# A change to a kernel

A Trainium2 kernel in raw Bass. Each change is traced through the code before it is run; then its result is given, and at the end why.

## The inputs

From the reference program:

~~~python
kernel_name = 'mk_sandwich_d1_jaxref_r4_050e3d'
_drawn_inputs = setup_inputs
def setup_inputs(seed: int=0):
    np.random.seed(seed)
    _w = jnp.asarray
    def _L0_attn_setup():
        import jax, jax.numpy as jnp
        import numpy as np
        H = 1024
        D = H // 4
        key = jax.random.key(seed)
        k1, k2, k3, k4, k5 = jax.random.split(key, 5)
        x = jax.random.normal(k1, (4, 1024, H), dtype=jnp.float32)
        s_in = 1.0 / np.sqrt(H)
        Wqkv = jax.random.normal(k2, (H, 3 * D), dtype=jnp.float32) * s_in
        bqkv = jax.random.normal(k3, (3 * D,), dtype=jnp.float32) * 0.01
        Wo = jax.random.normal(k4, (D, H), dtype=jnp.float32) * (1.0 / np.sqrt(D))
        bo = jax.random.normal(k5, (H,), dtype=jnp.float32) * 0.01
        return {'x': x, 'Wqkv': Wqkv, 'bqkv': bqkv, 'Wo': Wo, 'bo': bo}
    _L0_attn_in = _L0_attn_setup()
    def _L0_ffn_setup():
        import jax, jax.numpy as jnp
        import numpy as np
        D = 1024
        F = 2752
        B, S = (4, 512)
        key = jax.random.key(seed)
        k_x, k_g, k_u, k_d = jax.random.split(key, 4)
        scale = 0.02
        return {'x': jax.random.normal(k_x, (B, S, D), dtype=jnp.float32), 'W_gate': jax.random.normal(k_g, (F, D), dtype=jnp.float32) * scale, 'W_up': jax.random.normal(k_u, (F, D), dtype=jnp.float32) * scale, 'W_down': jax.random.normal(k_d, (D, F), dtype=jnp.float32) * scale}
    _L0_ffn_in = _L0_ffn_setup()
    _d = {'L0_attn_x': _L0_attn_in['x'], 'L0_attn_Wqkv': _L0_attn_in['Wqkv'], 'L0_attn_bqkv': _L0_attn_in['bqkv'], 'L0_attn_Wo': _L0_attn_in['Wo'], 'L0_attn_bo': _L0_attn_in['bo'], 'L0_ffn_W_gate': _L0_ffn_in['W_gate'], 'L0_ffn_W_up': _L0_ffn_in['W_up'], 'L0_ffn_W_down': _L0_ffn_in['W_down']}
    _x0 = _d['L0_attn_x']
    _d['L0_attn_x'] = jax.random.normal(jax.random.fold_in(jax.random.key(seed), 1), (1, 2048, 1024), dtype=_x0.dtype)
    del _x0
    return _d
def setup_inputs(seed=0):
    import zlib
    import numpy as np
    out = dict(_drawn_inputs(seed))
    spreads = {}
    factors = {}
    for name, (base, spread) in spreads.items():
        noise = np.random.default_rng([zlib.crc32(name.encode()), seed]).standard_normal(out[name].shape)
        drawn = base * np.exp(spread * noise) if base else spread * noise
        out[name] = jnp.asarray(drawn.astype(out[name].dtype))
    for name, factor in factors.items():
        out[name] = (out[name] * factor).astype(out[name].dtype)
    return out
~~~

## The kernel

This version passes the check below. Parts that the changes do not touch are left out, as marked.

~~~python
import concourse.bass as bass
from concourse import mybir
F32 = mybir.dt.float32
F32R = mybir.dt.float32r
ACT = mybir.ActivationFunctionType
ALU = mybir.AluOpType
AX = mybir.AxisListType
P = 128
S = 2048
C = 1024
D = 256
F = 2752
EPS = 1e-5
BANK = 512
KC = C // P
KD = D // P
WT = 3 * KD
TILES = S // P
BLOCK = 512
TPB = BLOCK // P
BLOCKS = S // BLOCK
FULL = F // P
REST = F - FULL * P
HALF = C // BANK
# ... lines 25 to 30 left out
KH = KC // 2
PASSES = 2
# ... lines 33 to 40 left out
LNT = TILES - TPB
A11, A12, A22, S1, S2, S3, S4 = range(7)
# ... lines 43 to 47 left out
T_OF = {1: TT3, 2: TT2, 3: TT1, 5: TT4}
Q_OF = {0: Q11, 4: Q21, 6: Q22}
DT_PLACE = (0, 2, 3, 1)
# ... lines 51 to 82 left out
def step_alloc(P_, s, x=0):
# ... lines 84 to 109 left out
SQ = 32
WGT = KP + 1 - EARLY
SUMS = 2 * TPB + 3
# ... lines 113 to 115 left out
def transformer_block(nc, x, xt, wqkv, bqk, bv, wo, bo, wffn, out):
    KB = 1024
    base = -(-nc.sbuf_base // 64) * 64
    def at(name, kb, shape, dt=F32):
        return nc.alloc_sbuf_tensor_at(name, [P] + shape, dt, offset=base + int(kb * KB))
# ... lines 121 to 123 left out
    xn_t = at("xn_t", 80, [2, KC, BLOCK], F32R)
    rows_first = at("rows_first", 0, [TPB, C])
    x_tile = at("x_tile", 16, [TPB, C])
    wqkv_raw = at("wqkv_raw", 48, [WT, KC, P])
    xt_f32 = at("xt_f32", 112, [KC, BLOCK])
# ... lines 129 to 133 left out
    wqk = at("wqk", 156, [2, KC, 2 * D], F32R)
    wv = at("wv", 188, [KC, 2, D], F32R)
# ... lines 136 to 147 left out
    xc = [at(f"xc{i}", 16 * i, [2, KH, BLOCK], F32R) for i in range(7)]
    xc_raw = [at(f"xc_raw{i}", 16 * i + 8, [KH, BLOCK]) for i in range(7)]
    last_w = at("last_w", 0, [2 * KP, 2, BLOCK], F32R)
    last_res = at("last_res", 88, [TPB, C])
    y_all = at("y_all", 112, [4, TPB, BANK])
# ... lines 153 to 157 left out
    gs = at("gs", 118, [4, BLOCK])
    hs = at("hs", 128, [8, BLOCK])
# ... lines 160 to 166 stand in the diff
    w_raw = at("w_raw", 160, [RING, BLOCK])
    slots = at("slots", 176, [SLOTS, 2, BLOCK], F32R)
# ... lines 169 to 184 left out
    neg_mean = tiny("neg_mean", [TPB])
    row_sum = tiny("row_sum", [1])
# ... lines 187 to 194 stand in the diff
    hsp_dram = nc.dram_tensor("hsp_dram", [PASSES, PRODS, KP, P, BLOCK], F32)
    stats_dram = nc.dram_tensor("stats_dram", [BLOCKS, 2, BLOCK], F32)
    sem = nc.alloc_semaphore
    class Norm:
        def __init__(self, name, places):
            self.places = places
            self.stats = tiny(name + "_stats", [places, 2, 6])
            self.moments = tiny(name + "_moments", [2, places])
            self.var_eps = tiny(name + "_var_eps", [places])
            self.rstd = tiny(name + "_rstd", [places])
# ... lines 205 to 209 left out
    norm_a = Norm("norm_a", 1)
    norm_l = Norm("norm_l", 1)
# ... lines 212 to 217 left out
    x_half_loaded = [sem(f"x_half_loaded{h}") for h in range(HALF)]
# ... lines 219 to 232 left out
    a_ready, a_copied, a_normed = sem("a_ready"), sem("a_copied"), sem("a_normed")
    x_res_loaded, x1_ready = sem("x_res_loaded"), sem("x1_ready")
    x1_stored, x1n_done = sem("x1_stored"), sem("x1n_done")
    cols_ready = sem("cols_ready")
    xq_ready, xq_evicted, xq_stored = sem("xq_ready"), sem("xq_evicted"), sem("xq_stored")
    xp_loaded, xs_done, xs_stored, t1_loaded = sem("xp_loaded"), sem("xs_done"), sem("xs_stored"), sem("t1_loaded")
    wdt_ready, wdt_stored = sem("wdt_ready"), sem("wdt_stored")
    wgt_stored = sem("wgt_stored")
    xc_loaded = [sem(f"xc_loaded{i}") for i in range(7)]
    s1_done, s2_done, s3_done, s4_done = sem("s1_done"), sem("s2_done"), sem("s3_done"), sem("s4_done")
    xc_high, a11_low, xc_low = sem("xc_high"), sem("a11_low"), sem("xc_low")
# ... lines 244 to 254 left out
    res_loaded = [sem(f"res_loaded{i}") for i in range(TPB)]
    last_res_loaded = sem("last_res_loaded")
    yn_done, y_summed, out_stored = sem("yn_done"), sem("y_summed"), sem("out_stored")
    def cols(i, width=P):
        return bass.ds(i * width, width) if type(i) is not int else slice(i * width, (i + 1) * width)
# ... lines 260 to 263 left out
    def source(n):
        P_, key = ORDER[n]
# ... lines 266 to 270 left out
        if j in T_OF:
            return tt[:, T_OF[j], :]
        return w_raw[:, 4 * pair_buffer(p) + Q_OF[j], :]
    def operand(n, part):
        if resident(ORDER[n]):
            return last_w[:, 2 * (ORDER[n][1][1] - (PRODS - 1) * KP) + ORDER[n][1][2], part, :]
        return slots[:, RING_OF[n] % SLOTS, part, :]
    def piece(tile, h, part=None):
# ... lines 279 to 284 stand in the diff
    def wait_xc_high(engine, P_, slot, h):
        engine.wait_ge(xc_high, 14 * P_ + 2 * XC_HIGH_ORDER.index(slot) + h + 1)
    def wait_xc_low(engine, P_, slot):
        if slot == A11:
            engine.wait_ge(a11_low, 2 * P_ + 2)
        else:
            engine.wait_ge(xc_low, 12 * P_ + 2 * XC_LOW_ORDER.index(slot) + 2)
    def wd_of(k):
        return wd_first[:] if k < EARLY else w_raw[:, 4 * (k % 2):4 * (k % 2) + 4, :]
    def x1_of(t):
        return x1n[:, t - (TILES - 2), :] if t >= TILES - 2 else x1_tile[t % 2][:]
# ... lines 296 to 305 left out
    with nc.Block() as block:
        @block.sync
        def _(sp):
            for h in range(HALF):
# ... lines 310 to 312 left out
            def load_rows(b, dst, loaded):
                rows = x[b * BLOCK:(b + 1) * BLOCK, :].rearrange("(p i) c -> p i c", i=TPB)
                sp.dma_start(dst[:], rows).then_inc(loaded, 16)
            def load_wqkv(m):
                sp.dma_start(wqkv_raw[:, m, :, :], wqkv[m]).then_inc(wqkv_loaded[m], 16)
            def store_stats(b):
                sp.wait_ge(norm_x.rstd_done, b * TPB + TPB)
                for part, stat in ((0, norm_x.moments[:, 0, :]), (1, norm_x.rstd[:, :])):
                    sp.dma_start(stats_dram[b, part, :].rearrange("(p i) -> p i", i=TPB),
                                 stat).then_inc(stats_stored, 16)
            def block_normed(b):
                sp.wait_ge(xt_normed, b * KC)
# ... lines 325 to 327 left out
            def load_transposed(b, h):
                k = cols(h, KC // 2)
# ... lines 330 to 336 left out
            def load_wd(k):
                for h in range(HALF):
# ... lines 339 to 362 left out
            for b in range(2, BLOCKS):
                if b == BLOCKS - 1:
# ... lines 365 to 370 left out
                if b < BLOCKS - 1:
# ... lines 372 to 376 left out
            block_normed(BLOCKS - 1)
# ... lines 378 to 386 left out
            def store_x1(t):
# ... lines 388 to 390 left out
                sp.dma_start(x1_dram[t * P:(t + 1) * P, :], x1_of(t)).then_inc(x1_stored, 16)
# ... lines 392 to 402 left out
                                 pair_quarters(p, h)).then_inc(w_loaded[buffer], 16)
            def store_sums(p):
                sp.wait_ge(t_ready, 4 * sum_rank(p) + 4)
                sp.dma_start(wgt_dram[:, p, :, :].rearrange("q p n -> p q n"), tt[:]).then_inc(wgt_stored, 16)
            def store_rest_sum():
                sp.wait_ge(rest_t_ready, 1)
                sp.dma_start(wrt_dram[:, :], w_raw[:, Q12, :]).then_inc(wgt_stored, 16)
            def store_cols(b):
                sp.wait_ge(cols_ready, TPB * b + TPB)
                if b > 0:
# ... lines 413 to 442 stand in the diff
            load_residual(1)
            store_wdt(EARLY)
# ... lines 445 to 453 stand in the diff
                k = EARLY + t - 1
# ... lines 455 to 466 left out
                if t == TILES - 1:
                    sp.wait_ge(pt_ready, 4 * TILES)
                    sp.dma_start(x_last[:], x[(TILES - 2) * P:TILES * P, :].rearrange(
                        "(i p) c -> p i c", i=2)).then_inc(x_res_loaded, 16)
                    sp.wait_ge(xs_stored, 64 * TPB)
                    sp.wait_ge(pv_ready, TILES)
# ... lines 473 to 482 stand in the diff
                if t == WGT + 2:
# ... lines 484 to 486 left out
            sp.wait_ge(wgt_stored, 48)
            load_pair(1)
            sp.wait_ge(a_copied, HALF * TILES)
            load_first_sum(S4)
            sp.wait_ge(w_low, pair_last(0, 0, T_OF) + 1)
            sp.dma_start(tt[:], wgt_dram[:, 1, :, :].rearrange("q p n -> p q n")).then_inc(t1_loaded, 16)
            def spill(P_, k):
                sp.wait_ge(s_done, 4 * KP * P_ + 4 * k + 4)
                if k < KP - 1:
                    sp.dma_start(hsp_dram[P_, :, k, :, :].rearrange("s p n -> p s n"),
# ... lines 497 to 504 left out
            def load_operand(n):
# ... lines 506 to 508 left out
                elif n == FIRST_DOWN[0]:
                    sp.wait_ge(w_low, pair_last(0, PAIRS - 2, range(PRODS)) + 1)
                elif n == FIRST_DOWN[0] + RING // 2:
                    sp.wait_ge(w_low, pair_last(0, PAIRS - 1, range(PRODS)) + 1)
                if key[0] == "r":
                    r = key[1]
                    part = wrt_dram[:, :] if r == 3 else wffn[0, :, r % 2 * BLOCK:(r % 2 + 1) * BLOCK]
                elif key[0] == "d":
                    i, k = key[1] // KP, key[1] % KP
                    kind, q = D_WEIGHT[i]
                    if key[2] == 0:
                        part = hsp_dram[P_, i, k, :, :]
                    elif kind == "q":
                        part = down_quarters(k, q // 2)[:, q % 2, :]
                    else:
                        part = wdt_dram[DT_PLACE[q], k, :, :]
                else:
                    p, j = key
                    if j in T_OF:
                        part = wgt_dram[T_OF[j], p, :, :]
                    else:
                        part = pair_quarters(p, Q_OF[j] // 2)[:, Q_OF[j] % 2, :]
# ... lines 531 to 551 stand in the diff
                    load_pair(p + 2)
                if p == 0:
                    store_x1(TILES - 2)
                    store_x1(TILES - 1)
                elif p + 1 < PAIRS:
                    store_sums(p + 1)
                i = late_tile(p, LATE_STORE)
                if i is not None:
                    for g in range(2):
                        store_late(i, g, res[:, 1, cols(g, BLOCK)].rearrange("p (k t) -> p k t", k=KH))
                i = late_tile(p, LATE_LOAD)
                if i is not None:
                    if i == 0:
                        sp.wait_ge(x1_stored, 16 * TILES)
                    sp.wait_ge(xq_stored, 32 * (LNT + i))
# ... lines 567 to 577 left out
            for n in range(FIRST_DOWN[0] + 10, ALLOCS):
                P_, key = ORDER[n]
                after = ORDER[n - lead] if n - lead >= FIRST_DOWN[0] else (0, None)
                if P_ == 0:
# ... lines 582 to 587 left out
                    if key == ("d", 20, 0):
                        sp.wait_ge(xq_stored, 32 * TILES)
# ... lines 590 to 593 left out
                    if key == ("d", 24, 0):
                        load_xc(1, A22, 1, 1)
                    if key == ("d", 26, 0):
                        load_xc(1, S2, 1, 0)
                    if key == ("d", 28, 0):
                        load_xc(1, S3, 0, 0)
                    if key == ("d", 30, 0):
                        load_xc(1, S4, 0, 1)
                    if key == ("d", 40, 0):
                        sp.wait_ge(wgt_stored, 16 * (PAIRS + 1))
                        for i in range(TPB):
                            load_res(0, 0, i, i)
                if P_ == 1:
# ... lines 607 to 632 left out
                    if key == ("d", 20, 0):
                        sp.wait_ge(slot_used, used(1, (MIXED, 6)))
                        sp.dma_start(last_res[:], x1_dram[S - BLOCK:S, :].rearrange(
# ... lines 636 to 642 left out
            for i in range(TPB):
                for h in range(HALF):
# ... lines 645 to 651 stand in the diff
            pool.memset(minus_half[:], -0.5)
            pool.memset(eps[:], EPS).then_inc(scalars_set, 1)
# ... lines 654 to 657 left out
            def rstd(norm, n, i):
                pool.wait_ge(norm.moments_done, n + 1)
                pool.tensor_tensor(norm.var_eps[:, i:i + 1], norm.moments[:, 1, i:i + 1], eps[:],
                                   ALU.add).then_inc(norm.eps_added, 1)
                pool.wait_ge(norm.eps_added, n + 1)
                pool.tensor_tensor(norm.rstd[:, i:i + 1], norm.var_eps[:, i:i + 1], minus_half[:],
                                   ALU.pow).then_inc(norm.rstd_done, 1)
            def sum_x1(t):
                pool.wait_ge(x_res_loaded, x_res_count(t))
                pool.wait_ge(a_normed, t + 1)
                pool.tensor_tensor(x1_of(t), x1_of(t), x_res_of(t), ALU.add).then_inc(x1_ready, 1)
            for n in range(2 * TPB):
                rstd(norm_x, n, n % TPB)
# ... lines 671 to 684 left out
            for b in range(1, BLOCKS - 1):
                for i in range(TPB):
                    rstd(norm_x, b * TPB + (TPB + i), i)
                pool.wait_ge(xt_low, (b + 1) * 2 * TPB)
                down_sums(b - 1)
            pool.wait_ge(xt_normed, (BLOCKS - 1) * KC)
# ... lines 691 to 696 left out
            def pair_sums(p, buffer=None, between=None):
# ... lines 698 to 703 left out
                if n > 0:
                    pool.wait_ge(wgt_stored, 16 * (n + (n > 1)))
# ... lines 706 to 708 left out
                if between is not None:
                    rstd(norm_a, between, 0)
                last_sum(p, raw, n)
            def three_sums(raw, n):
                pool.tensor_tensor(tt[:, TT1, :], w_raw[:, raw + Q12, :], w_raw[:, raw + Q11, :],
                                   ALU.subtract).then_inc(t_ready, 1)
                pool.tensor_tensor(tt[:, TT3, :], w_raw[:, raw + Q22, :], w_raw[:, raw + Q12, :],
                                   ALU.subtract).then_inc(t_ready, 1)
                pool.wait_ge(t_ready, 4 * n + 1)
                pool.tensor_tensor(tt[:, TT2, :], w_raw[:, raw + Q22, :], tt[:, TT1, :],
                                   ALU.subtract).then_inc(t_ready, 1)
            def last_sum(p, raw, n):
                if p > 1:
                    pool.wait_ge(w_low, pair_alloc(0, p - 1, 5) + 1)
                pool.wait_ge(t_ready, 4 * n + 3)
# ... lines 724 to 734 stand in the diff
                pool.tensor_tensor(a12, a12, a11, ALU.subtract).then_inc(xs_done, 1)
            def pool_low(n):
                pool.wait_ge(w_high, n + 1)
                pool.tensor_tensor(operand(n, LOW), source(n), operand(n, HIGH).bitcast(F32),
# ... lines 739 to 744 stand in the diff
                    rstd(norm_l, t - 3, 0)
                    pool.wait_ge(x1n_done, t - 2)
                if t > 2 and EARLY + t - 1 < KP:
                    down_sums(EARLY + t - 1)
                if t == WGT + 1:
                    pair_sums(1, pair_buffer(0))
# ... lines 751 to 771 stand in the diff
            def clear_rest(P_):
                if P_ == 0:
                    pool.wait_ge(slot_used, used(0, ("r", 1)))
                pool.memset(h_rest[0:REST, :, :], 0.0).then_inc(rest_cleared, 1)
            def hidden_sums(P_, k):
                n = 4 * KP * P_ + 4 * k
                if k < KP - 1:
                    a12, a22 = hs[:, HA12, :], hs[:, HA22, :]
                    pool.wait_ge(c11_done, P_ * (PAIRS // 2) + k + 1)
                    pool.wait_ge(h_done, h_count(P_, 2 * k + 1, 2))
                else:
                    a12, a22 = h_rest[:, 0, :], h_rest[:, 1, :]
# ... lines 784 to 787 left out
                pool.tensor_tensor(hs[:, HS1, :], hs[:, HA21, :], a22, ALU.add).then_inc(s_done, 1)
                pool.wait_ge(s_done, n + 1)
                pool.tensor_tensor(hs[:, HS2, :], a22, hs[:, HS3, :], ALU.subtract).then_inc(s_done, 1)
# ... lines 791 to 793 left out
                pool.tensor_tensor(hs[:, HS4, :], a12, hs[:, HS2, :], ALU.subtract).then_inc(s_done, 1)
            def sum_y(P_, T, i):
                n = 8 * P_ + 4 * T + i
                pool.wait_ge(yn_done, n + 1)
                if P_ == 1 and T == 1:
                    pool.wait_ge(last_res_loaded, 16)
                    rows = last_res[:, i, :]
                else:
                    place = (1, 2, 3, 1)[i] if T else i
                    count = (16, 32, 32, 32)[place] if P_ == 0 and T else 16
                    if P_ == 0 and T and i == 3:
# ... lines 805 to 811 stand in the diff
            def rstd_y(P_, T, i):
                rstd(norm_y, 8 * P_ + 4 * T + i, i)
            def out_block(P_, T):
                rstd_y(P_, T, 0)
                for i in range(1, TPB):
                    rstd_y(P_, T, i)
# ... lines 818 to 823 stand in the diff
            sum_x1(TILES - 1)
            for p in range(PAIRS):
# ... lines 826 to 829 left out
                if late_tile(p, LATE_STATS) is not None:
                    rstd(norm_l, LNT + late_tile(p, LATE_STATS), 0)
# ... lines 832 to 846 left out
        @block.scalar
        def _(act):
# ... lines 849 to 888 left out
            with act.Fori(0, BLOCKS - 1) as b:
                qk_out(b)
                act.wait_ge(xt_normed, b * KC + KC // 2)
                for i in range(TPB):
                    xt_piece(b * TPB + i, i, 0)
                    if i == 0:
                        act.wait_ge(xt_normed, b * KC + KC)
# ... lines 896 to 901 left out
            qk_out(BLOCKS - 1)
            def q_split(t):
                if type(t) is not int or t > 0:
                    act.wait_ge(s_ready, t * 4)
                else:
                    act.wait_ge(q_copied, KD * BLOCKS)
# ... lines 908 to 924 left out
            def evict_late(i, g):
                act.wait_ge(xq_ready, 2 * i + g + 1)
                act.copy(res[:, 1, cols(g, BLOCK)].rearrange("p (k t) -> p k t", k=KH),
                         ps[:, late_bank(g), :].rearrange("p (k t) -> p k t", k=KH)).then_inc(xq_evicted, 1)
            def high(n):
# ... lines 930 to 938 left out
                elif key[0] == "r":
# ... lines 940 to 942 left out
                        act.wait_ge(rest_t_ready, 1)
                else:
                    p, j = key
                    if j in Q_OF:
                        act.wait_ge(w_loaded[pair_buffer(p)], pair_loads(p))
                    elif p == 1:
                        act.wait_ge(t1_loaded, 16)
                    else:
                        act.wait_ge(t_ready, 4 * sum_rank(p) + {3: 1, 1: 2, 2: 3, 5: 4}[j])
                act.copy(operand(n, HIGH), source(n)).then_inc(w_high, 1)
            def next_high(n):
                high_from[0] = max(high_from[0], n)
# ... lines 955 to 959 left out
            def split_high(P_, slot):
                for h in range(2):
                    split_high_half(P_, slot, h)
            def split_high_half(P_, slot, h):
# ... lines 964 to 970 stand in the diff
            def attend(t):
# ... lines 972 to 978 left out
                if t == TILES - 1:
                    act.wait_ge(xs_stored, 64 * TPB)
                    act.wait_ge(xq_stored, 32 * LNT)
# ... lines 982 to 986 left out
            first = (BLOCKS - 1) * TPB
# ... lines 988 to 1004 left out
            split_high(0, A22)
# ... lines 1006 to 1011 left out
            def copy_m1(P_, p):
                gp = P_ * PAIRS + p
                act.wait_ge(slot_used, used(P_, (p, 0)))
                if gp == 0:
                    act.wait_ge(xq_stored, 32 * LNT)
# ... lines 1017 to 1023 stand in the diff
                    act.wait_ge(c11_done, P_ * (PAIRS // 2) + p // 2)
# ... lines 1025 to 1031 left out
            def gates(P_):
                for key in gate_order(P_):
# ... lines 1034 to 1036 left out
                    if p == "r":
# ... lines 1038 to 1042 left out
                        if P_ == 0 and j < 3:
                            split_high(0, (S1, S3, S4)[j])
# ... lines 1045 to 1056 left out
                    if early and j == 0:
                        split_high(0, S2)
# ... lines 1059 to 1062 left out
                    if P_ == 0 and j == 5:
                        for g, stage in enumerate((LATE_NORM, LATE_MORE)):
                            if late_tile(p, stage) is not None:
                                evict_late(late_tile(p, stage), g)
            def copy_out(P_, i, k):
# ... lines 1068 to 1073 left out
                act.copy(y_all[:, dst, k, :], ps[:, (4, 0, 4)[i - 1] + k, :]).then_inc(d_copied, 1)
            def downs(P_):
                for i in range(PRODS if P_ == 0 else PRODS - 1):
                    for k in range(KP):
# ... lines 1078 to 1080 left out
                        if P_ == 0:
                            if i == 1 and 5 <= k < 11:
                                split_high_half(1, (A11, A12, A22)[(k - 5) // 2], (k + 1) % 2)
                            if i == 2 and k in (7, 8):
                                split_high_half(1, S1, (k + 1) % 2)
                            if i == 3 and 5 <= k < 9:
                                split_high_half(1, (S3, S2)[(k - 5) // 2], (k + 1) % 2)
                            if i == 4 and k in (7, 8):
                                split_high_half(1, S4, (k + 1) % 2)
            gates(0)
            downs(0)
            for i in range(TPB):
                act.wait_ge(slot_used, used_step(0, STEPS - 1))
                act.copy(y_all[:, YC21, i, :], ps[:, 4 + i, :]).then_inc(c21_copied, 1)
            gates(1)
            downs(1)
            for i in range(TPB):
                act.wait_ge(mean_negated, i + 1)
                for h in range(HALF):
# ... lines 1100 to 1103 left out
        def _(dve):
# ... lines 1105 to 1109 left out
            def moments(norm, i):
                dve.bn_aggr(norm.moments[:, :, i], norm.stats[:, i, :, :]).then_inc(norm.moments_done, 1)
# ... lines 1112 to 1133 left out
            def scale(b, k):
                dve.wait_ge(xt_centred, b * KC + (k + 1 - KC))
# ... lines 1136 to 1158 left out
            def project(b, more):
# ... lines 1160 to 1171 left out
                for k in range(1, KC):
                    centre(b + 1, k)
                for k in range(KC):
# ... lines 1175 to 1182 left out
            for h in range(HALF):
# ... lines 1184 to 1186 left out
            moments(norm_x, 0)
            def x_moments(i):
                x_stats(i)
                stats_in(norm_x, i)
                moments(norm_x, i)
# ... lines 1192 to 1208 left out
            for i in range(TPB):
# ... lines 1210 to 1213 left out
                moments(norm_x, i)
            split_wqk(3)
            dve.wait_ge(bqkv_loaded, 32)
            with dve.Fori(0, BLOCKS - 2) as b:
                project(b, True)
            project(BLOCKS - 2, False)
            dve.wait_ge(wo_high, 1)
            low(wo_sb[:, LOW, :, :], wo_raw[:], wo_sb[:, HIGH, :, :]).then_inc(wo_low, 1)
            k_split(BLOCKS - 1)
# ... lines 1223 to 1243 left out
            def pt_split(t, g, bank):
                dve.wait_ge(pt_high, t * 4 + (g + 1))
                k = slice(4 * g, 4 * g + 4)
                low(probs_t[:, LOW, k, :], ps[:, bank, :].rearrange("p (k t) -> p k t", k=4),
# ... lines 1248 to 1254 stand in the diff
            def a_stats(t):
                dve.wait_ge(a_copied, t * 2 + 2)
                if t > 0:
                    dve.wait_ge(norm_a.moments_done, t)
                row_stats(norm_a, 0, x1_of(t))
                stats_in(norm_a, t)
# ... lines 1261 to 1264 left out
            def a_norm(t):
                normed(norm_a, t, 0, x1_of(t), a_normed)
            def a_moments(t):
                if t > 0:
                    dve.wait_ge(a_normed, t)
                moments(norm_a, 0)
# ... lines 1271 to 1282 left out
            def split_low(P_, slot):
                for h in range(2):
                    split_low_half(P_, slot, h)
            def split_low_half(P_, slot, h):
                wait_xc_high(dve, P_, slot, h)
                if P_ == 1 and slot in (A22, S3):
                    dve.wait_ge(s2_done, h + 1)
                if P_ == 1 and slot == S2:
                    dve.wait_ge(s4_done, h + 1)
                low(piece(xc[slot], h, LOW), piece(xc_raw[slot], h),
# ... lines 1293 to 1300 stand in the diff
                dve.wait_ge(s1_done, h + 1)
                dve.wait_ge(s3_done, h + 1)
                dve.tensor_tensor(piece(xc_raw[S2], h), piece(xc_raw[A22], h), piece(xc_raw[S3], h),
                                  ALU.subtract).then_inc(s2_done, 1)
            def x1_norm(t, g):
                u = t - 3
                if g == 1:
                    dve.wait_ge(x1_ready, u + 1)
                    row_stats(norm_l, 0, x1_of(u))
                if g == 2:
# ... lines 1311 to 1327 stand in the diff
                    ot_split(t - 2)
# ... lines 1329 to 1351 left out
            first = (BLOCKS - 1) * TPB
# ... lines 1353 to 1377 left out
            def rest_mult(P_, b):
                dve.wait_ge(rest_silued, 2 * P_ + b + 1)
                rows = slice(REST, P)
                dve.tensor_tensor(h_rest[rows, b, :], h_rest[rows, b, :], ps[rows, 2 + b, :],
# ... lines 1382 to 1390 left out
            def post(P_, p, j):
# ... lines 1392 to 1402 left out
                if j == 3:
                    if is_up(p):
# ... lines 1405 to 1411 stand in the diff
                    dve.wait_ge(u3_done, gp + 1)
# ... lines 1413 to 1440 left out
            def late_norm(p, j):
                i = late_tile(p, LATE_STATS)
                if i is not None and j == 0:
                    dve.wait_ge(late_loaded, 16 * i + 16)
                    row_stats(norm_l, 0, res[:, 1, :])
                if i is not None and j == 1:
                    stats_in(norm_l, LNT + i)
                    moments(norm_l, 0)
                i = late_tile(p, LATE_NORM)
                if i is not None and j == 0:
                    normed(norm_l, LNT + i, 0, res[:, 1, :], x1n_done)
# ... lines 1452 to 1464 left out
            def gates(P_):
                for place, key in enumerate(gate_order(P_)):
                    n = ALLOC[P_, key]
                    p, j = key
                    if P_ == 1:
                        if place < 2 * TPB:
                            (y_stats, y_moments)[place % 2](0, 1, place // 2)
                        if place % 2 and 3 <= place < 2 * TPB + 3:
                            y_norm(0, 1, (place - 3) // 2)
                    if p == "r":
# ... lines 1475 to 1478 left out
                        if P_ == 0 and j < 3:
                            split_low(0, (S1, A22, S2)[j])
# ... lines 1481 to 1484 left out
                    if P_ == 0 and p == 0:
                        if j == 4:
                            split_low(0, S3)
# ... lines 1488 to 1511 left out
            def y_norm(P_, T, i):
                dve.wait_ge(norm_y.rstd_done, 8 * P_ + 4 * T + i + 1)
# ... lines 1514 to 1583 left out
        def _(pe):
# ... lines 1585 to 1694 left out
            pe.wait_ge(k_low, KD * BLOCKS)
# ... lines 1696 to 1704 left out
            def rest(P_, r):
                n = ALLOC[P_, ("r", r)]
                slot = (A11, A12, S1, A22)[r]
                pe.wait_ge(w_low, n + 1)
                wait_xc_low(pe, P_, slot)
# ... lines 1710 to 1726 left out
            pe.wait_ge(a_copied, HALF * (last_tile - 1))
            project_output(0)
            project_output(1)
            def product(P_, p, j):
# ... lines 1731 to 1740 left out
                if p == 1 and j == 0:
                    if P_ == 0:
                        pe.wait_ge(a_copied, HALF * TILES)
# ... lines 1744 to 1772 left out
            def transpose_late(i, g):
                p = 4 * i + LATE_NORM + g
                if g == 0:
                    pe.wait_ge(x1n_done, LNT + i + 1)
                pe.wait_ge(u2_done, p + 1)
                transposes(4 * (p % 2) + 1, KH * g, res[:, 1, :], KH).then_inc(xq_ready, 1)
            def gates(P_):
                for p, j in gate_order(P_):
# ... lines 1781 to 1786 left out
                    if P_ == 0 and p == 0 and j == 0:
                        pe.wait_ge(ot_low, TILES)
                        pe.wait_ge(a_copied, HALF * last_tile)
# ... lines 1790 to 1829 left out
def kernel(**inputs):
# ... lines 1831 to 1845 left out
    for h in range(HALF):
        part = down[:, h * BANK:(h + 1) * BANK]
# ... lines 1848 to 1871 left out
~~~

## The check

Each version is built for the chip and then run in the instruction-level simulator with its race detector on. The run must end, and the outputs must be finite and agree with the reference within bounds. A version can fail by a data race, a semaphore race, a deadlock, NaN or inf, wrong values, a read of memory that it has not written, or a refusal by the build. The simulator fills memory that was never written with NaN and refuses most reads of bytes that still belong to an earlier tile.

## Change 1, to the kernel above

~~~diff
--- before.py
+++ after.py
@@ -160,7 +160,7 @@
     x1n = at("x1n", 128, [2, C])
     res = at("res", 144, [TPB, C])
     h_rest = at("h_rest", 144, [2, BLOCK])
-    x_cols = at("x_cols", 176, [KC, P // SQ, TPB, SQ])
+    x_cols = at("x_cols", 176, [2, P // SQ, KH, TPB, SQ])
     first_a1 = at("first_a1", 148, [2, KH, P])
     first_a2 = at("first_a2", 200, [2, KH, P])
     tt = at("tt", 152, [4, BLOCK])
@@ -187,8 +187,8 @@
     inv_sum = tiny("inv_sum", [1])
     ps = nc.alloc_psum_tensor("ps", [P, 8, BANK], F32)
     x1_dram = nc.dram_tensor("x1_dram", [S, C], F32)
-    xq_dram = nc.dram_tensor("xq_dram", [PASSES, 2, 2, P, KH, BLOCK], F32)
-    xs_dram = nc.dram_tensor("xs_dram", [4, P, KH, BLOCK], F32)
+    xq_dram = nc.dram_tensor("xq_dram", [PASSES, 2, 2, P, TPB, KH, P], F32)
+    xs_dram = nc.dram_tensor("xs_dram", [4, P, TPB, KH, P], F32)
     wdt_dram = nc.dram_tensor("wdt_dram", [4, KP, P, BLOCK], F32)
     wgt_dram = nc.dram_tensor("wgt_dram", [4, PAIRS, P, BLOCK], F32)
     wrt_dram = nc.dram_tensor("wrt_dram", [P, BLOCK], F32)
@@ -279,6 +279,10 @@
         if part is None:
             return tile[:, 2 * h:2 * h + 2, :]
         return tile[:, part, 2 * h:2 * h + 2, :]
+    def first_part(i, n):
+        if i % 2:
+            return tt[:, n, :].rearrange("p (k t) -> p k t", k=KH)
+        return (first_a1, first_a2)[n // 2][:, n % 2, :, :]
     XC_HIGH_ORDER = (A11, A12, A22, S1, S3, S2, S4)
     XC_LOW_ORDER = (A12, S1, A22, S3, S2, S4)
     POOL_LOWS = 4
@@ -413,30 +417,35 @@
                     sp.wait_ge(xq_stored, 128 * b)
                 for g in range(2):
                     for a in range(P // SQ):
-                        sp.dma_start(xq_dram[b // 2, b % 2, g, :, :, cols(a)].rearrange(
-                                         "(b j) k n -> j k b n", j=SQ),
-                                     x_cols[a * SQ:(a + 1) * SQ, KH * g:KH * g + KH, :, :, :].rearrange(
-                                         "j k b u i -> j k b (u i)")).then_inc(xq_stored, 16)
+                        sp.dma_start(xq_dram[b // 2, b % 2, g, :, a, :, :].rearrange("(b j) k n -> j b (k n)", j=SQ),
+                                     x_cols[a * SQ:(a + 1) * SQ, g, :, :, :, :].rearrange(
+                                         "j b k u i -> j b (k u i)")).then_inc(xq_stored, 16)
             def store_late(i, g, tile):
                 sp.wait_ge(xq_evicted, 2 * i + g + 1)
                 if g == 0:
                     sp.wait_ge(xq_stored, 32 * (LNT + i))
-                sp.dma_start(xq_dram[1, 1, g, :, :, cols(i)], tile).then_inc(xq_stored, 16)
+                sp.dma_start(xq_dram[1, 1, g, :, i, :, :], tile).then_inc(xq_stored, 16)
+            def load_columns(slot, part):
+                for k in range(KH):
+                    sp.dma_start(xc_raw[slot][:, k, :].rearrange("p (a n) -> p a n", a=TPB),
+                                 part[:, :, k, :]).then_inc(xc_loaded[slot], 16)
             def load_xc(P_, slot, block, g):
-                sp.dma_start(xc_raw[slot][:], xq_dram[P_, block, g]).then_inc(xc_loaded[slot], 16)
+                load_columns(slot, xq_dram[P_, block, g])
             def load_first_sum(slot):
-                sp.dma_start(xc_raw[slot][:], xs_dram[(S1, S2, S3, S4).index(slot)]).then_inc(xc_loaded[slot], 16)
+                load_columns(slot, xs_dram[(S1, S2, S3, S4).index(slot)])
             def load_first(i):
-                sp.wait_ge(xq_stored, 256)
-                if i > 0:
-                    sp.wait_ge(xs_stored, 64 * i)
-                for block, tile in enumerate((first_a1, first_a2)):
-                    for g in range(2):
-                        sp.dma_start(tile[:, g, :, :], xq_dram[0, block, g, :, :, cols(i)]).then_inc(xp_loaded, 16)
+                if i == 0:
+                    sp.wait_ge(xq_stored, 256)
+                elif i == 1:
+                    sp.wait_ge(wgt_stored, 48)
+                else:
+                    sp.wait_ge(xs_stored, 64 * (i - 1))
+                for n in range(4):
+                    sp.dma_start(first_part(i, n), xq_dram[0, n // 2, n % 2, :, i, :, :]).then_inc(xp_loaded, 16)
             def store_first_sums(i):
                 sp.wait_ge(xs_done, 4 * i + 4)
-                for j, part in enumerate((first_a2[:, 1], first_a1[:, 0], first_a2[:, 0], first_a1[:, 1])):
-                    sp.dma_start(xs_dram[j, :, :, cols(i)], part).then_inc(xs_stored, 16)
+                for j, n in enumerate((3, 0, 2, 1)):
+                    sp.dma_start(xs_dram[j, :, i, :, :], first_part(i, n)).then_inc(xs_stored, 16)
             load_residual(0)
             load_wd(EARLY)
             load_wd(EARLY + 1)
@@ -445,9 +454,14 @@
             for t in range(2, TILES):
                 if SUMS <= t < SUMS + TPB:
                     load_first(t - SUMS)
+                if t >= 6 and t % TPB == 2:
+                    store_cols(t // TPB - 1)
+                if SUMS < t < SUMS + TPB:
+                    store_first_sums(t - SUMS - 1)
                 if t == TILES - 1:
                     sp.wait_ge(q_low, TILES)
                     load_xc(0, A11, 0, 0)
+                    store_first_sums(TPB - 1)
                     sp.wait_ge(s_ready, 4 * TILES)
                     load_xc(0, A12, 0, 1)
                     load_xc(0, A22, 1, 1)
@@ -473,10 +487,6 @@
                     load_first_sum(S1)
                     load_first_sum(S3)
                     load_first_sum(S2)
-                if t >= 6 and t % TPB == 2:
-                    store_cols(t // TPB - 1)
-                if SUMS <= t < SUMS + TPB:
-                    store_first_sums(t - SUMS)
                 store_x1(t - 2)
                 if t < TILES - 2:
                     load_residual(t)
@@ -531,21 +541,19 @@
                 sp.dma_start(w_raw[:, tile_of(n), :], part).then_inc(tile_loaded[tile_of(n)], 16)
             def row_block(block, i):
                 return slice(block * BLOCK + i * P, block * BLOCK + (i + 1) * P)
-            def column_rows(dram, block, i):
-                rows = dram[block * BLOCK:(block + 1) * BLOCK, :]
-                if block == BLOCKS - 1:
-                    return rows[i * P:(i + 1) * P, :]
-                return rows.rearrange("(u a j) c -> a u j c", u=TPB, j=SQ)[i]
+            def column_rows(block, i, u):
+                return slice(block * BLOCK + u * P + i * SQ, block * BLOCK + u * P + (i + 1) * SQ)
             def load_late(i):
                 sp.dma_start(res[:, 1, :], x1_dram[row_block(BLOCKS - 1, i), :]).then_inc(late_loaded, 16)
             def load_res(P_, T, i, place):
-                sp.dma_start(res[:, place, :], column_rows(x1_dram, 2 * P_ + T, i)).then_inc(res_loaded[place], 16)
+                for u in range(TPB):
+                    sp.dma_start(res[u * SQ:(u + 1) * SQ, place, :],
+                                 x1_dram[column_rows(2 * P_ + T, i, u), :]).then_inc(res_loaded[place], 16)
             def store_out(P_, T, i):
                 sp.wait_ge(y_summed, 8 * P_ + 4 * T + i + 1)
-                rows = column_rows(out, 2 * P_ + T, i)
-                sp.dma_start(rows.rearrange("p (h n) -> p h n" if 2 * P_ + T == BLOCKS - 1
-                                            else "u j (h n) -> u j h n", h=HALF),
-                             y_all[:, 2 * T:2 * T + 2, i, :]).then_inc(out_stored, 16)
+                for u in range(TPB):
+                    sp.dma_start(out[column_rows(2 * P_ + T, i, u), :].rearrange("p (h n) -> p h n", h=HALF),
+                                 y_all[u * SQ:(u + 1) * SQ, 2 * T:2 * T + 2, i, :]).then_inc(out_stored, 16)
             for p in range(PAIRS):
                 if p + 2 < PAIRS:
                     sp.wait_ge(w_low, pair_last(0, p, range(PRODS)) + 1)
@@ -645,7 +653,7 @@
                     sp.wait_ge(y_summed, 8 + TPB + 2 * i + h + 1)
                     sp.dma_start(out[row_block(BLOCKS - 1, i), cols(h, BANK)],
                                  y_all[:, YC21 + h, i, :]).then_inc(out_stored, 16)
-            sp.wait_ge(out_stored, 16 * (TILES + TPB))
+            sp.wait_ge(out_stored, 64 * LNT + 16 * HALF * TPB)
         @block.gpsimd
         def _(pool):
             pool.memset(ident[:], 0.0).then_inc(ident_cleared, 1)
@@ -724,11 +732,13 @@
                 pool.tensor_tensor(tt[:, TT4, :], w_raw[:, raw + Q21, :], tt[:, TT2, :],
                                    ALU.subtract).then_inc(t_ready, 1)
             def first_sums(i):
-                a11, a12, a21, a22 = first_a1[:, 0], first_a1[:, 1], first_a2[:, 0], first_a2[:, 1]
+                a11, a21, a22 = first_part(i, 0), first_part(i, 2), first_part(i, 3)
                 pool.wait_ge(xp_loaded, 64 * i + 64)
                 pool.tensor_tensor(a22, a21, a22, ALU.add).then_inc(xs_done, 1)
                 pool.wait_ge(xs_done, 4 * i + 1)
                 pool.tensor_tensor(a21, a11, a21, ALU.subtract).then_inc(xs_done, 1)
+            def more_first_sums(i):
+                a11, a12, a22 = first_part(i, 0), first_part(i, 1), first_part(i, 3)
                 pool.wait_ge(xs_done, 4 * i + 2)
                 pool.tensor_tensor(a11, a22, a11, ALU.subtract).then_inc(xs_done, 1)
                 pool.wait_ge(xs_done, 4 * i + 3)
@@ -739,6 +749,7 @@
                                    ALU.subtract).then_inc(w_low, 1)
             def attend(t):
                 if t == TILES - 1:
+                    more_first_sums(TPB - 1)
                     for n in range(POOL_LOWS):
                         pool_low(n)
                 if 3 <= t < TILES - 1:
@@ -751,21 +762,23 @@
                 if t == WGT + 2:
                     pair_sums(0)
                     rest_sum()
+                if SUMS < t < SUMS + TPB:
+                    more_first_sums(t - SUMS - 1)
+                rstd(norm_a, t - 2, 0)
+                sum_x1(t - 2)
                 if SUMS <= t < SUMS + TPB:
                     first_sums(t - SUMS)
-                rstd(norm_a, t - 2, 0)
-                sum_x1(t - 2)
             for t in range(2, TILES):
                 attend(t)
             def sum_s3(h):
                 if h == 0:
-                    pool.wait_ge(xc_loaded[S3], 32)
-                    pool.wait_ge(xc_loaded[S2], 32)
+                    pool.wait_ge(xc_loaded[S3], 128)
+                    pool.wait_ge(xc_loaded[S2], 128)
                 pool.tensor_tensor(piece(xc_raw[S3], h), piece(xc_raw[S3], h), piece(xc_raw[S2], h),
                                    ALU.subtract).then_inc(s3_done, 1)
             def sum_s4(h):
                 if h == 0:
-                    pool.wait_ge(xc_loaded[S4], 32)
+                    pool.wait_ge(xc_loaded[S4], 128)
                 pool.wait_ge(s2_done, h + 1)
                 pool.tensor_tensor(piece(xc_raw[S4], h), piece(xc_raw[S4], h), piece(xc_raw[S2], h),
                                    ALU.subtract).then_inc(s4_done, 1)
@@ -805,7 +818,7 @@
                         count = 48
                     if P_ == 1:
                         count = (32, 64, 48, 48)[place]
-                    pool.wait_ge(res_loaded[place], count)
+                    pool.wait_ge(res_loaded[place], TPB * count)
                     rows = res[:, place, :]
                 y = y_all[:, 2 * T:2 * T + 2, i, :]
                 pool.tensor_tensor(y, y, rows.rearrange("p (h n) -> p h n", h=HALF), ALU.add).then_inc(y_summed, 1)
@@ -818,6 +831,7 @@
                     sum_y(P_, T, i - 1)
                 sum_y(P_, T, TPB - 1)
             clear_rest(0)
+            pool.wait_ge(xs_stored, 64 * TPB)
             pair_sums(2, between=TILES - 2)
             sum_x1(TILES - 2)
             rstd(norm_a, TILES - 1, 0)
@@ -964,7 +978,7 @@
                 if P_ == 1 and slot in (S1, S2, S3, S4):
                     act.wait_ge((s1_done, s2_done, s3_done, s4_done)[(S1, S2, S3, S4).index(slot)], h + 1)
                 elif h == 0:
-                    act.wait_ge(xc_loaded[slot], 16 * P_ + 16)
+                    act.wait_ge(xc_loaded[slot], 64 * P_ + 64)
                 if P_ == 0 and slot == S4 and h == 0:
                     act.wait_ge(x1_stored, 16 * (TILES - 2))
                 act.copy(piece(xc[slot], h, HIGH), piece(xc_raw[slot], h)).then_inc(xc_high, 1)
@@ -1017,7 +1031,7 @@
                 if gp > 1:
                     act.wait_ge(u2_done, gp - 1)
                 if P_ == 1 and p == 0:
-                    act.wait_ge(out_stored, 16 * TPB)
+                    act.wait_ge(out_stored, 64 * TPB)
                 act.copy(e1_of(P_, p)[:], ps[:, 4 * (p % 2), :]).then_inc(e1_done, 1)
             def silu_c11(P_, p):
                 if p >= 2:
@@ -1248,7 +1262,7 @@
                     probs_t[:, HIGH, k, :]).then_inc(pt_low, 1)
             def a_out(t, h):
                 if t >= TILES - 2:
-                    dve.wait_ge(cols_ready, LNT - 2 + t - (TILES - 2) + 1)
+                    dve.wait_ge(cols_ready, LNT)
                 dve.wait_ge(a_ready, t * 2 + (h + 1))
                 dve.tensor_tensor(x1_of(t)[:, cols(h, BANK)], ps[:, 4 + h, :], bo_sb[:, cols(h, BANK)],
                                   ALU.add).then_inc(a_copied, 1)
@@ -1293,8 +1307,8 @@
                     piece(xc[slot], h, HIGH)).then_inc(a11_low if slot == A11 else xc_low, 1)
             def sum_s1(h):
                 if h == 0:
-                    dve.wait_ge(xc_loaded[S2], 32)
-                    dve.wait_ge(xc_loaded[A22], 32)
+                    dve.wait_ge(xc_loaded[S2], 128)
+                    dve.wait_ge(xc_loaded[A22], 128)
                 dve.tensor_tensor(piece(xc_raw[S1], h), piece(xc_raw[S2], h), piece(xc_raw[A22], h),
                                   ALU.add).then_inc(s1_done, 1)
             def sum_s2(h):
@@ -1311,17 +1325,18 @@
                     stats_in(norm_l, u)
                     moments(norm_l, 0)
                 if g == 3:
-                    if u > 1:
-                        dve.wait_ge(cols_ready, u - 1)
+                    if u > 0:
+                        dve.wait_ge(cols_ready, u)
                     dve.wait_ge(norm_l.rstd_done, u + 1)
-                    dve.tensor_scalar(x1n[:, u % 2, :], x1_of(u), norm_l.moments[:, 0, 0:1], norm_l.rstd[:, 0:1],
+                    dve.tensor_scalar(x1n[:, 0, :], x1_of(u), norm_l.moments[:, 0, 0:1], norm_l.rstd[:, 0:1],
                                       ALU.subtract, ALU.mult).then_inc(x1n_done, 1)
             def x1_blocks(u):
                 dve.wait_ge(x1n_done, u + 1)
                 if u >= TPB and u % TPB == 0:
                     dve.wait_ge(xq_stored, 32 * u)
-                dve.transpose(x_cols[:, :, :, u % TPB, :].rearrange("p k b i -> p (k b) i"),
-                              x1n[:, u % 2, :].rearrange("p (m i) -> p m i", i=SQ)).then_inc(cols_ready, 1)
+                dve.transpose(x_cols[:, :, :, :, u % TPB, :].rearrange("p g b k i -> p g k b i"),
+                              x1n[:, 0, :].rearrange("p (g k b i) -> p g k b i", g=2, k=KH, i=SQ)
+                              ).then_inc(cols_ready, 1)
             def attend(t):
                 invert_sum(t - 1)
                 if t >= 2:
@@ -1405,7 +1420,7 @@
                         if P_ or p > 1:
                             dve.wait_ge(hsp_stored, 16 * ((KP + 2) * P_ + pair_k(p)))
                         if P_ == 1 and p == 1:
-                            dve.wait_ge(out_stored, 16 * 2 * TPB)
+                            dve.wait_ge(out_stored, 64 * 2 * TPB)
                         if P_ == 0 and p == 1:
                             dve.wait_ge(x1_stored, 16 * TILES)
                     dve.wait_ge(slot_used, used(P_, (p, 3)))
~~~

### Trace

1. Diff, in order.
 - `x_cols` becomes [2, 4, KH, TPB, SQ], still 16 KiB at 176..192.
 - `xq_dram` and `xs_dram` gain a tile dimension [P, TPB, KH, P].
 - New `first_part(i, n)`: odd `i` lives in `tt` (152..160), even `i` in `first_a1`/`first_a2`.
 - `store_cols`, `store_late`, `load_xc`, `load_first_sum` follow the new layout; `xc_loaded` gets 64 per load.
 - `load_first` waits `xq_stored`, `wgt_stored` 48 or `xs_stored`; `store_first_sums` trails by one tile.
 - `store_cols` moves earlier in SP's iteration.
 - `load_res`/`store_out` split in four; `out_stored` and `res_loaded` rescaled.
 - Pool: `first_sums` split in two; a wait on `xs_stored` before `pair_sums(2)`.
 - ACT and DVE: waits times four; `a_out` waits `cols_ready` LNT.
 - DVE: one `x1n` buffer, new transpose pattern.

2. Layout. `x_cols` has 2*4*4*4*32 = 4096 floats, 16 KiB as before. The transpose output "p g k b i" has strides 2048, 128, 512, 1: four element steps, which the Trainium skill's SBUF page gives as the operand's 4-D form. The input `(g k b i)` of `x1n[:, 0, :]` is column order: block k, 32-group b, column i. After the 32x32 transposition partition a*32+j holds column j of group b for token a*32+i of tile u. `store_cols` then writes partition (b j), piece a, and (k u i), so tokens of piece a run over (u i). Block row i, partition u*32+j is token u*128+i*32+j, which is what `column_rows` now gives. The layout agrees.

3. Counts. `load_columns` issues KH = 4 DMAs, 64 per load; first load 64, second 128, matching `64 * P_ + 64` and `128`. `load_res` issues 4 DMAs, matching `TPB * count`. `store_out` issues 64 per call: three blocks of 4 calls give 64*12 = `64 * LNT`, plus 4*2 stores of 16 for the last block. The intermediate waits 64*4 and 64*8 match. These close.

4. Single `x1n` buffer. Can tile u overwrite before u-1 is transposed? `x1_norm` waits `cols_ready` u for u > 0, which is `x1_blocks(u-1)`. The call site of `x1_blocks` is left out; the wait closes the data hazard. In `a_out`, tiles 14 and 15 go into `x1n[0]` and `x1n[1]`, last normalised tile 11: `cols_ready` 12 covers it.

5. First sums, times. SUMS = 11. SP t=11: `load_first(0)` waits `xq_stored` 256, issued at t=6 and t=10. Pool attend(11) ends with `first_sums(0)`, attend(12) does `more_first_sums(0)`; SP t=12 issues `load_first(1)` then waits `xs_done` 4. Pool attend(12) ends with `first_sums(1)` on `xp_loaded` 128. SP t=13: `load_first(2)` on `xs_stored` 64, when only store 0 is issued. SP t=14: `load_first(3)` on 128. At t=15 SP waits `q_low` 16, then `xs_done` 16 from `more_first_sums(3)`, first in pool attend(15). No cycle appears in the printed lines. `load_first(1)` needs `wgt_stored` 48, three stores: they must be issued by t=11; WGT + 2 = KP + 3 - EARLY, with EARLY left out, so that depends on an unseen constant and gives no finding.

6. Moved `store_cols`. At t=6 it waits `cols_ready` 4, from tile 3, whose `x1_ready` comes from pool attend(5). It still precedes `store_x1(t-2)` and `load_residual(t)`, as before; only the weight traffic of iteration t is now behind it, and nothing printed for tile 3 waits on that. Closes.

7. `tt` reuse: who owns 152..160 between t=12 and t=15? Writers of `tt`: `pair_sums(1, ...)` at WGT+1, then `pair_sums(0)` at WGT+2. `pair_sums` of rank 1 waits for one store, so pair 1's sums leave for DRAM and pair 0's then stand in `tt`. `store_sums` copies pair 0 out to `wgt_dram` too. The new `load_first(1)` waits `wgt_stored` 48, so the overwrite does not disturb those DMA reads. Is the DRAM copy the only reader of pair 0's sums?

8. Readers: `source(n)` ends with `if j in T_OF: return tt[:, T_OF[j], :]`. In ACT's `high(n)`: for j in T_OF, `elif p == 1: act.wait_ge(t1_loaded, 16)`, else `t_ready` at `4 * sum_rank(p) + {...}`. So only pair 1 is reloaded into `tt`; pair 0 is read straight from `tt` on the strength of `t_ready` 5..8, met once `pair_sums(0)` ran. SP confirms: after the loop it waits `w_low` at `pair_last(0, 0, T_OF) + 1` before it loads `wgt_dram[:, 1]` into `tt`, which protects pair 0's contents until its operands are split.

9. Could the reads precede t=12? ACT's attend waits `xs_stored, 64 * TPB` and `xq_stored, 32 * LNT` at t == TILES - 1; the operand slots begin at 176, where `x_cols` lives until those stores. Pool's first `pool_low(n)`, n = 0..3, which wait `w_high` n+1 from the first operand on, are also at t = 15. So pair 0's highs come after all four `xs_stored` groups, hence after `load_first(1)` and `load_first(3)` and their in-place sums in `tt`.

10. Is anything reloading pair 0's sums? The diff adds no load of `wgt_dram[:, 0]` to `tt`, and the unchanged code before it had no need of one. The new `pool.wait_ge(xs_stored, 64 * TPB)` guards only pair 2's sums. Thus `operand` HIGH for pair 0, j = 1, 2, 3, 5 in pass 0 holds transformed x columns instead of weight sums. The LOW part reads the same `source(n)`, so it is consistently wrong.

11. Kind of failure. The bytes were written and are finite. ACT's read follows `xs_stored` 256, which follows the loads, pool's writes and SP's stores, so it is ordered: no data race. x columns are of order one against 0.02-scale weights, so the hidden products of pair 0 are far off in the first pass, and the down projection spreads that through its outputs.

12. Forecast: layout, counts and slot recycling hold. The certain fault is pair 0's sums overwritten in `tt`, giving finite wrong values. Lesser possibilities are a hang if the unseen EARLY puts the sum stores after t=12's load, and a refusal of the four-step transpose.

Verdict before the run: it gives wrong values (chance of passing: 6 in 100).

### Result

The version failed with a semaphore race.

~~~text
SemaphoreRace: SP (I-331) increments semaphore 188:xp_loaded from 64 to 80 and is not ordered after Pool (I-1984)'s wait for it >= 64, which can be met by SP (I-321) (incremented it to 16), SP (I-322) (incremented it to 32), SP (I-323) (incremented it to 48), SP (I-324) (incremented it to 64) and also by SP (I-322) (incremented it to 32), SP (I-323) (incremented it to 48), SP (I-324) (incremented it to 64) and this update: on hardware the wait may pass after either.
~~~

## Trying a fix

`first_sums(0)` on Pool waits for `xp_loaded` 64, counting SP's four loads from `load_first(0)`. `load_first(1)` waits only for `wgt_stored` 48, so its first update, 64 to 80, follows neither that wait nor those loads and may replace one of them. The new `elif i == 1` branch set this off. A wait for `xp_loaded` `64 * i` before each later load orders its updates after every counted one. Independently, steps 7 to 10 hold: odd tiles overwrite pair 0's sums in `tt`. SP must reload them once `xs_stored` reaches `64 * TPB`, and ACT must wait for that reload, with pair 1's count raised to 32.

~~~diff
--- before.py
+++ after.py
@@ -441,4 +441,6 @@
                 else:
                     sp.wait_ge(xs_stored, 64 * (i - 1))
+                if i > 0:
+                    sp.wait_ge(xp_loaded, 64 * i)
                 for n in range(4):
                     sp.dma_start(first_part(i, n), xq_dram[0, n // 2, n % 2, :, i, :, :]).then_inc(xp_loaded, 16)
@@ -463,4 +465,6 @@
                     load_xc(0, A11, 0, 0)
                     store_first_sums(TPB - 1)
+                    sp.wait_ge(xs_stored, 64 * TPB)
+                    sp.dma_start(tt[:], wgt_dram[:, 0, :, :].rearrange("q p n -> p q n")).then_inc(t1_loaded, 16)
                     sp.wait_ge(s_ready, 4 * TILES)
                     load_xc(0, A12, 0, 1)
@@ -960,6 +964,6 @@
                     if j in Q_OF:
                         act.wait_ge(w_loaded[pair_buffer(p)], pair_loads(p))
-                    elif p == 1:
-                        act.wait_ge(t1_loaded, 16)
+                    elif p < 2:
+                        act.wait_ge(t1_loaded, 16 * p + 16)
                     else:
                         act.wait_ge(t_ready, 4 * sum_rank(p) + {3: 1, 1: 2, 2: 3, 5: 4}[j])
~~~

Every later `xp_loaded` update now follows all counted ones. The `tt` reload follows the last `xs_stored` group and the completed weight-sum stores; pair 1's load waits for pair 0's lows, so the shared semaphore stays ordered. The added waits need only DMAs already issued. Main risks: a left-out ACT line likely fixes when the first pair 0 sum is read, and an earlier read would hang. The moved `store_cols` and the new transpose may also hide a fault. Chance of passing: 66 in 100.

The patched version passed the check.

The pass confirms the order of `xp_loaded` and that the left-out lines do not hang on the reload; no run tested the `tt` hunks alone, and the patched version was not run on a chip. It cures the race but gives up overlap between consecutive first-part loads. "The added waits need only DMAs already issued" is false of ACT's, which needs SP's new reload.

## Why change 1 failed

A wait for at least a count is safe from an increment it did not count if that increment is ordered after the wait, or after the increments that it counted. Before the change, `load_first(i)` waited for `xs_stored` at `64 * i`; those stores followed Pool's sums of tile i-1, and so its wait.

The second fault has its own rule: a finished copy to DRAM frees a buffer only for that copy. A later reader of the buffer, here the split of pair 0's operands, needs the contents kept or reloaded before it reads.

A chip can be harmed by the race too. The Trainium skill's DMA page says that two DMAs in flight on one semaphore can fill the count early and leave stale data. `first_sums(0)` could then sum unloaded bytes (not run).

The trace in hindsight. Step 5 held the race in its hands: "SP t=12 issues `load_first(1)` then waits `xs_done` 4". It tested this only for a cycle and did not ask whether load 1's increments were ordered after the wait for load 0. Step 3 recounted other load semaphores and skipped `xp_loaded`. Step 12's "counts ... hold" is therefore false as a finding of safety, since the total fits but not whose DMAs make it. "Slot recycling hold" in the same sentence contradicts steps 7 to 10.

The verdict's wrong values are not what the run reported. The fault in `tt` follows from the printed lines, except that the place of ACT's first read of a pair 0 sum rests on left-out lines. The race was reported first and no run had the race cured without the reload, so its wrong values were not seen. The patched version reloads pair 0's sums. The hang over EARLY and the refused transpose did not come about: the patched version keeps the `wgt_stored` 48 wait and the new transpose, and passes.

To carry over. When loads are double-buffered and a load's gate moves earlier, check for each wait on their shared completion semaphore whether the next load's increments are ordered after it, or after the increments it counts; a matching total does not show whose DMAs made it.
